# A change to a kernel

A Trainium2 kernel in raw Bass. Each change is traced through the code before it is run; then its result is given, and at the end why.

## The inputs

The reference program's inputs, by name, type and shape:

~~~text
L0_attn_x: float32 [2, 1024, 256]
L0_attn_W_key: float32 [64, 256]
L0_attn_W_value: float32 [64, 256]
L0_attn_W_output: float32 [256, 64]
L0_attn_W_shift: float32 [256, 256]
L0_attn_gate: float32 [256]
L0_attn_time_decay: float32 [64]
L0_attn_time_first: float32 [64]
L0_attn_ln_gamma: float32 [256]
L0_attn_ln_beta: float32 [256]
L0_ffn_W0: float32 [1024, 256]
L0_ffn_bias0: float32 [1024]
L0_ffn_W1: float32 [256, 1024]
L0_ffn_bias1: float32 [256]
L1_attn_Wq: float32 [256, 256]
L1_attn_bq: float32 [256]
L1_attn_Wk: float32 [256, 256]
L1_attn_bk: float32 [256]
L1_attn_Wv: float32 [256, 256]
L1_attn_bv: float32 [256]
L1_attn_Wo: float32 [256, 256]
L1_attn_bo: float32 [256]
L1_ffn_gate_w: float32 [8, 256]
L1_ffn_expert_fc1: float32 [8, 176, 256]
L1_ffn_expert_fc2: float32 [8, 176, 256]
L1_ffn_expert_proj: float32 [8, 256, 176]
L1_ffn_shared_fc1: float32 [704, 256]
L1_ffn_shared_fc2: float32 [704, 256]
L1_ffn_shared_proj: float32 [256, 704]
L1_ffn_shared_gate_w: float32 [1, 256]
~~~

## The kernel

This version passes the check below. Parts that the changes do not touch are left out, as marked.

~~~python
from contextlib import ExitStack
import math
import numpy as np
import concourse.bass as bass
from concourse import mybir
F32, F16 = mybir.dt.float32, mybir.dt.float16
ALU, ACT, AX = mybir.AluOpType, mybir.ActivationFunctionType, mybir.AxisListType
P = 128
B, T, D = 2, 1024, 256
KD = D // P
GT = 4
GW = GT * P
NG = B * T // GW
# ... lines 14 to 21 left out
H = 16
DH = D // H
TT = T // P
HH = H // 2
QH = 4
NQ = B * H // QH
VW = DH + 1
KR = 4 + 3 * DH
KM = 96
QC = T // 512
MU = QH * TT
# ... lines 33 to 63 left out
def block_kernel(nc, x_in, w_in, small_in, rows_in, ident_in, sel_in, order_in, masks_in, alibi_in, out):
    ctx = ExitStack()
    with ctx:
        def sb(name, shape, dt):
            return ctx.enter_context(nc.sbuf_tensor(name, shape, dt))
        def sem(name):
            return ctx.enter_context(nc.semaphore(name))
# ... lines 71 to 86 left out
        x = sb("x", [P, NG * GT, D], F32)
        xTh = sb("xTh", [P, KD, NG * GW], F16)
        xTl = sb("xTl", [P, KD, NG * GW], F16)
# ... lines 90 to 99 left out
        stage_raw = sb("stage", [P, NG * GT * D], F32)
# ... lines 101 to 107 left out
        hT = sb("hT", [P, FC, GW], F16)
        t16 = sb("t16", [P, 2, 2 * D], F16)
        sg = moe_part("sg", [P, 2, GW], F32)
        pr = moe_part("pr", [P, 2, GW], F32)
        u32 = moe_part("u32", [P, 2, GW], F32)
        uh = moe_part("uh", [P, 2, GW], F16)
        ul = moe_part("ul", [P, 2, GW], F16)
# ... lines 115 to 125 left out
        cT = sb("cT", [2 * NR, GW], F16)
# ... lines 127 to 132 left out
        zTh = wkv_part("zTh", [P, 2, KD, GW], F16)
        zTl = wkv_part("zTl", [P, 2, KD, GW], F16)
# ... lines 135 to 138 left out
        ka = wkv_part("ka", [P, GW], F32)
        eg = ka[:, 0:D]
        ev = wkv_part("ev", [P, GW], F32)
        kb = wkv_part("kb", [P, GW], F32)
        wkv = wkv_part("wkv", [P, GW], F32)
        decayw = wkv_part("decayw", [P, GW], F32)
        st32 = wkv_part("st32", [P, GW], F32)
        sth = wkv_part("sth", [P, GW], F16)
        stl = wkv_part("stl", [P, GW], F16)
# ... lines 148 to 153 left out
        vals = att_part("vals", [P, B * 2 * TT * HH * VW], F32)
        vals_by = vals.rearrange("p (m t h c) -> p m t h c", m=B * 2, t=TT, h=HH)
        prob_t = att_part("prob_t", [P, 2, QH * 512], F32).rearrange("p a (j c) -> p a j c", j=QH)
        rest = prob_t.rearrange("p a j c -> p (a j c)")
        p32 = rest[:, 0:2 * GW].rearrange("p (a c) -> p a c", a=2)
        psplit = rest[:, 2 * GW:4 * GW].bitcast(F16).rearrange("p (a h c) -> p a h c", a=2, h=2)
        att = stage_raw[:].rearrange("p (t d) -> p t d", d=QH * DH)
        aTh, aTl = [wh[:, i * KD * GW:(i + 1) * KD * GW].rearrange("p (k c) -> p k c", k=KD) for i in range(2)]
        o32 = t16[:].rearrange("p a b -> p (a b)").bitcast(F32)
        mxs = sb("mxs", [P, MU], F32)
        mneg = sb("mneg", [P, QC, MU // QC], F16)
        vq = hT[:, 1:1 + 2 * TT * QH * VW * 2 // GW + 1, :].rearrange("p a b -> p (a b)").bitcast(F32)[
            :, 0:2 * TT * QH * VW].rearrange("p (a t r) -> p a t r", a=2, t=TT)
        mT = hT[0:MU // QC, 0, :].rearrange("p (a h c) -> p a h c", a=2, h=QC)
# ... lines 168 to 170 left out
        low_banks = [ctx.enter_context(nc.psum_tensor(f"bank{i}", [P, 512], F32)) for i in range(2)]
        mid = ctx.enter_context(nc.psum_tensor("mid", [P, 4, 512], F32))
        bank = [low_banks[0][:], low_banks[1][:]] + [mid[:, i, :] for i in range(4)]
        ybank = ctx.enter_context(nc.psum_tensor("ybank", [P, 2, 512], F32))
        tp = bank[0].bitcast(F16).rearrange("p (k c) -> p k c", k=KD)
        order4 = order[:].unsqueeze(1).to_broadcast([P, GT, NE])
        zth_bank, ztl_bank = [[bank[i].bitcast(F16).rearrange("p (k c) -> p k c", k=KD) for i in pair]
                              for pair in ((1, 2), (3, 1))]
        y_of = [ybank, mid[:, 0:2, :]]
        ath_bank, atl_bank = [bank[i].bitcast(F16).rearrange("p (k c) -> p k c", k=KD) for i in (2, 3)]
        ya = [mid[:, 2:4, :]] * 2 + [ybank] * 2
# ... lines 182 to 190 left out
        x_done = sem("x_done")
# ... lines 192 to 201 left out
        tl_ready = sem("tl_ready")
        xTh_done = sem("xTh_done")
        xTl_done = sem("xTl_done")
# ... lines 205 to 255 left out
        qk_ready = sem("qk_ready")
# ... lines 257 to 261 left out
        scratch_done = [sem(f"scratch_done{i}") for i in range(2)]
        pos_done = sem("pos_done")
        fill_done = sem("fill_done")
        vones_done = sem("vones_done")
        vq_done = sem("vq_done")
        op_in = [sem(f"op_in{i}") for i in range(2)]
        ql_in = [sem(f"ql_in{i}") for i in range(2)]
# ... lines 269 to 288 left out
        op_dram = nc.dram_tensor("scratch_operands", [2, B * 2, KR * HH, T], F16).ap()
        RT_STEPS = 16
        def tokens(g, t=0, n=GW):
            return bass.ds(g * GW + t * P, n)
        def tiles(g, t=0, n=GT):
            return bass.ds(g * GT + t, n)
        def W(parts, col, n, rows_=P):
            return parts[0:rows_, col:col + n]
# ... lines 297 to 304 left out
        def pe_transpose_low(pe, n, ns):
            pe.wait_ge(nl_done, ns + 1)
# ... lines 307 to 311 left out
        def pe_router(pe, ns, g):
            pe.wait_ge(xTl_done, ns + 1)
            for t in range(GT):
                for i, (xs, ws) in enumerate(((xTh, wh), (xTh, wl), (xTl, wh))):
                    for k in range(KD):
                        last = nc.tensor.matmul(bank[0][:, t * NR:(t + 1) * NR], xs[:, k, tokens(g, t, P)],
                                                W(ws, O_RT + k * NR, NR), start=(i == 0 and k == 0),
# ... lines 319 to 325 left out
        def pe_ffn(pe, n, f, g, steps):
            pe.wait_ge(xTh_done, n + 1)
            def hidden(c):
                for k in range(KD):
                    for i, ws in enumerate((wh, wl)):
                        last = nc.tensor.matmul(bank[2 + c % 4], W(ws, O_W0 + k * FF + c * P, P),
                                                xTh[:, k, tokens(g)], start=(k == 0 and i == 0),
                                                stop=(k == KD - 1 and i == 1))
                last.then_inc(h_ready, 1)
            def project(c):
                pe.wait_ge(gelu_done, FC * f + c + 1)
                if c == 0:
                    pe.wait_ge(x_done, n + 1)
                    pe.wait_ge(w_low, 5)
                for t in range(GT):
                    for i, ws in enumerate((wh, wl)):
                        last = nc.tensor.matmul(ybank[:, t // 2, (t % 2) * D:(t % 2 + 1) * D],
                                                hT[:, c, t * P:(t + 1) * P], W(ws, O_W1 + c * D, D),
# ... lines 344 to 347 left out
            for c in range(FC):
# ... lines 349 to 351 left out
                for step in steps.get(c, ()):
# ... lines 353 to 355 left out
        def pe_moe(pe, n, ns, m, g, steps):
            def hidden(c):
                rows_ = P if c < MC - 1 else ML
                for off, bk in ((O_F1, bank[2 + c % 2]), (O_F2, bank[4 + c % 2])):
                    for k in range(KD):
                        for i, (ws, xs) in enumerate(((wh, xTh), (wh, xTl), (wl, xTh))):
                            last = nc.tensor.matmul(bk[0:rows_, :], W(ws, off + k * FM + c * P, rows_),
                                                    xs[:, k, tokens(g)], start=(k == 0 and i == 0),
                                                    stop=(k == KD - 1 and i == 2))
                    if off == O_F1:
# ... lines 366 to 368 left out
                nc.tensor.matmul(bank[1][0:rows_, :], sel[:, c * P:c * P + rows_], cT[:],
                                 start=True, stop=True).then_inc(C_ready, 1)
            def project(c):
                rows_ = P if c < MC - 1 else ML
                pe.wait_ge(ul_done, MC * m + c + 1)
                if c == 0:
                    pe.wait_ge(x_done, n + 1)
                for t in range(GT):
                    for i, (us, ws) in enumerate(((uh, wh), (uh, wl), (ul, wh))):
                        last = nc.tensor.matmul(ybank[:, t // 2, (t % 2) * D:(t % 2 + 1) * D],
                                                us[0:rows_, c % 2, t * P:(t + 1) * P],
                                                W(ws, O_PR + c * D, D, rows_),
# ... lines 381 to 385 left out
            pe.wait_ge(xTl_done, ns + 1)
            pe.wait_ge(cT_done, m + 1)
            for c in range(MC):
# ... lines 389 to 391 left out
                for step in steps.get(c, ()):
                    step(pe)
            project(MC - 1)
        def pe_wkv(pe, b):
# ... lines 396 to 398 left out
            pe.wait_ge(xTl_done, q + 2)
            pe.wait_ge(x_done, n + 1)
            for j in range(2):
                for t in range(GT):
                    for i, (xs, ws) in enumerate(((xTh, wh), (xTh, wl), (xTl, wh))):
                        for k in range(KD):
                            last = nc.tensor.matmul(y_of[j][:, t // 2, (t % 2) * D:(t % 2 + 1) * D],
                                                    xs[:, k, bass.ds((2 * b + 1 - j) * GW + t * P, P)],
                                                    W(ws, O_SH + k * D, D),
                                                    start=(i == 0 and k == 0), stop=(i == 2 and k == KD - 1))
                last.then_inc(sh_ready, 1)
            for parts, banks, done, ready in ((zh, zth_bank, zh_done, zth_ready), (zl, ztl_bank, zl_done, ztl_ready)):
                for j in range(2):
# ... lines 412 to 414 left out
                    for t in range(GT):
                        for k in range(KD):
                            last = nc.tensor.transpose(banks[j][:, k, t * P:(t + 1) * P],
                                                       parts[:, j, t, k * P:(k + 1) * P], ident[:])
                    last.then_inc(ready, 1)
            for j in range(2):
                pe.wait_ge(zTh_done, q + j + 1)
                pe.wait_ge(zTl_done, q + j + 1)
                for off, bk in ((O_WK, bank[4]), (O_WV, bank[5])):
                    for k in range(KD):
                        for i, (ws, zs) in enumerate(((wh, zTh), (wh, zTl), (wl, zTh))):
                            last = nc.tensor.matmul(bk[j * NST:(j + 1) * NST, :], W(ws, off + k * NST, NST),
# ... lines 427 to 429 left out
            pe.wait_ge(xTl_done, q + 2)
# ... lines 431 to 434 left out
            nc.tensor.matmul(bank[1][NST:2 * NST, 0:1], ident32[0:NST, 0:NST], st32[0:NST, GW - 1:GW],
                             start=True, stop=True).then_inc(carry_ready, 1)
            for j in range(2):
# ... lines 438 to 440 left out
                for t in range(GT):
                    for i, (ss, ws) in enumerate(((sth, wh), (sth, wl), (stl, wh))):
                        last = nc.tensor.matmul(y_of[j][:, t // 2, (t % 2) * D:(t % 2 + 1) * D],
                                                ss[rows_, t * P:(t + 1) * P], ws[rows_, O_WO:O_WO + D],
                                                start=(i == 0), stop=(i == 2))
                last.then_inc(y_ready, 1)
                if j == 0:
                    pe.wait_ge(xTl_done, q + 3)
# ... lines 449 to 455 left out
        def act_high_out(act, n, g):
            act.wait_ge(th_ready, n + 1)
            nc.scalar.copy(xTh[:, :, tokens(g)], tp).then_inc(xTh_done, 1)
# ... lines 459 to 464 left out
        def act_weights(act, r, j):
            act.wait_ge(w_in_done[j], 16 * (r + 1))
            nc.scalar.activation(wh[:, bass.ds((RING * r + j) * WCH, WCH)], stage[:, j, :], ACT.Copy,
                                 scale=WS).then_inc(w_high, 1)
        def act_ffn(act, f, steps):
            for c in range(FC):
                act.wait_ge(h_ready, FC * f + c + 1)
                nc.scalar.activation(hT[:, c, :], bank[2 + c % 4], ACT.Gelu, bias=small[:, S_B0 + c:S_B0 + c + 1],
                                     scale=1 / WS).then_inc(gelu_done, 1)
                for step in steps.get(c, ()):
                    step(act)
        def act_moe(act, m, steps):
            for c in range(MC):
                rows_ = P if c < MC - 1 else ML
                act.wait_ge(h1_ready, MC * m + c + 1)
                nc.scalar.activation(sg[0:rows_, c % 2, :], bank[2 + c % 2][0:rows_, :], ACT.Silu,
# ... lines 481 to 483 left out
                for step in steps.get(c, ()):
                    step(act)
        def act_wkv(act, b):
# ... lines 487 to 495 left out
            nc.scalar.activation(ka[:], bank[4], ACT.Exp, scale=-1 / WS).then_inc(ek_done, 1)
            act_high_out(act, n + 2, (q + 2) % NG)
# ... lines 498 to 505 left out
            act_high_out(act, n + 3, (q + 3) % NG)
# ... lines 507 to 509 left out
        def dve_moments(dve, n, g, first=False):
            dve.wait_ge(x_done, 1 if first else n - 2)
# ... lines 512 to 531 left out
        def dve_low(dve, n, ns):
            dve.wait_ge(nh_done, n + 1)
            if not isinstance(ns, int) or ns:
                dve.wait_ge(tl_ready, ns)
            nc.vector.tensor_tensor(nl[:], n32[:], nh[:], ALU.subtract).then_inc(nl_done, 1)
        def dve_low_out(dve, ns, g):
            dve.wait_ge(tl_ready, ns + 1)
            nc.vector.tensor_copy(xTl[:, :, tokens(g)], tp).then_inc(xTl_done, 1)
# ... lines 540 to 543 left out
        def dve_routes(dve, m):
# ... lines 545 to 552 left out
            step(nc.vector.tensor_scalar(lg[:], bank[0][:, 0:GT * NR].rearrange("p (t r) -> p t r", r=NR), 1 / WS,
# ... lines 554 to 587 left out
        def dve_weights(dve, r, j):
            dve.wait_ge(w_high, RING * r + j + 1)
            c = bass.ds((RING * r + j) * WCH, WCH)
            nc.vector.scalar_tensor_tensor(wl[:, c], stage[:, j, :], WS, wh[:, c], ALU.mult,
                                           ALU.subtract).then_inc(w_low, 1)
        def dve_ffn_sum(dve, n, f, g):
            dve.wait_ge(y_ready, n + 1)
            for h in range(2):
                nc.vector.scalar_tensor_tensor(t16[:, h, :].rearrange("p (t d) -> p t d", t=2),
                                               ybank[:, h, :].rearrange("p (t d) -> p t d", t=2), 1 / WS,
                                               row(R_B1, 2), ALU.mult, ALU.add).then_inc(t16_done, 1)
            for h in range(2):
                dve.wait_ge(t16_done, 2 * f + h + 1)
                xs = x[:, tiles(g, 2 * h, 2), :]
                last = nc.vector.scalar_tensor_tensor(xs, t16[:, h, :].rearrange("p (t d) -> p t d", t=2), 0.5, xs,
                                                      ALU.mult, ALU.add)
            last.then_inc(x_done, 1)
        def dve_sum(dve, n, g, factor, y=ybank):
            dve.wait_ge(y_ready, n + 1)
            for h in range(2):
                xs = x[:, tiles(g, 2 * h, 2), :]
                last = nc.vector.scalar_tensor_tensor(xs, y[:, h, :].rearrange("p (t d) -> p t d", t=2), factor, xs,
                                                      ALU.mult, ALU.add)
            last.then_inc(x_done, 1)
        def dve_moe(dve, m, steps):
            for c in range(MC):
# ... lines 614 to 616 left out
                nc.vector.tensor_tensor(pr[0:rows_, c % 2, :], bank[4 + c % 2][0:rows_, :], sg[0:rows_, c % 2, :],
                                        ALU.mult).then_inc(pr_done, 1)
                dve.wait_ge(pr_done, MC * m + c + 1)
                nc.vector.tensor_tensor(u32[0:rows_, c % 2, :], bank[1][0:rows_, :], pr[0:rows_, c % 2, :],
                                        ALU.mult).then_inc(u32_done, 1)
                for step in steps.get(c, ()):
                    step(dve)
        def dve_wkv(dve, b):
            n, q = 4 + 2 * b, 2 * b
            na, nb, ga, gb = n + 2, n + 3, (q + 2) % NG, (q + 3) % NG
# ... lines 627 to 674 left out
            nc.vector.scalar_tensor_tensor(wkv[:], bank[5], 1 / WS, ev[:], ALU.mult, ALU.mult).then_inc(wkv_done, 1)
# ... lines 676 to 680 left out
            nc.vector.tensor_tensor_scan(st32[NST:2 * NST, :], decayw[NST:2 * NST, :], wkv[NST:2 * NST, :],
                                         bank[1][NST:2 * NST, 0:1], ALU.mult, ALU.add).then_inc(st_done, 1)
# ... lines 683 to 686 left out
                if j == 0:
                    dve_skip(dve, nb, 1)
            dve_low(dve, nb, q + 3)
            for j in range(2):
                dve_sum(dve, n + j, 2 * b + j, 1 / WS, y_of[j])
            dve_low_out(dve, q + 3, gb)
        def pool_root(pool, n, src, dst, src_done, dst_done):
            pool.wait_ge(src_done, n + 1)
            nc.gpsimd.tensor_tensor(dst[:], src[:], mhalf[:], ALU.pow).then_inc(dst_done, 1)
        def pool_moe(pool, m, steps):
            for c in range(MC):
                rows_ = P if c < MC - 1 else ML
                pool.wait_ge(uh_done, MC * m + c + 1)
                nc.gpsimd.tensor_tensor(ul[0:rows_, c % 2, :], u32[0:rows_, c % 2, :], uh[0:rows_, c % 2, :],
                                        ALU.subtract).then_inc(ul_done, 1)
                for step in steps.get(c, ()):
                    step(pool)
        STEPS = [(qc, kt) for qc in reversed(range(QC)) for kt in range(4 * (qc + 1))]
        NS = len(STEPS)
        HEAVY = MU // QC
        M_SLOTS = {}
        for v in range(MU):
            slot = 2 + 28 * v // HEAVY if v < HEAVY else 31 + 17 * (v - HEAVY) // HEAVY
            M_SLOTS.setdefault(slot, []).append(v)
        M_OUT = sum(len(vs) for slot, vs in M_SLOTS.items() if slot < QH * (4 * QC + 2))
        HALF = 4 * QC
# ... lines 713 to 719 stand in the diff
                for m in range(KD):
                    o = 2 * i + m
                    if o >= 2:
# ... lines 723 to 763 stand in the diff
            last.then_inc(v_done, 1)
        PLACES = (((0, 2), (1,)), ((0, 1), (2,)))
        def sp_qkv(sp, a, b, j):
            for o in range(4):
                for part, done in ((0, ph_done), (1, pl_done)):
# ... lines 769 to 775 stand in the diff
            op = (qop, kop)[c]
            src = op_dram[c, bass.ds(i, 1), :, q * 512:(q + 1) * 512].rearrange("m (r h) n -> r (m h) n", h=HH)
            sp.dma_start(op[par][0:KR, q, :, :], src[:, par * QH:(par + 1) * QH, :]).then_inc(done, 16)
        def sp_load_upper(sp, i, par):
            sp_load(sp, i, par, 1, 1, op_in[par])
            sp_load(sp, i, par, 0, 1, op_in[par])
        def sp_load_lower(sp, i, par):
            sp_load(sp, i, par, 1, 0, op_in[par])
            sp_load(sp, i, par, 0, 0, ql_in[par])
        def block_of(v):
            return v % HEAVY // GT, GT * (QC - 1 - v // HEAVY) + v % GT
        def pe_max_block(pe, u, par, v):
            j, qt = block_of(v)
            pe.wait_ge(mx_done, MU * u + v + 1)
            dst = mid[:, 2 * (v % 2):2 * (v % 2) + 2, :]
            n = (qt + 1) * P
            for q in range(-(-n // 512)):
                w = min(512, n - q * 512)
                nc.tensor.matmul(dst[:, q, 0:w], qop[par][0:KM, qt // GT, j, (qt % GT) * P:(qt % GT + 1) * P],
                                 kop[par][0:KM, q, j, 0:w], start=True, stop=False, skip_group_check=True)
            nc.tensor.matmul(dst[:, qt // 4, (qt % 4) * P:(qt % 4 + 1) * P], ident[:], masks[:, 0, :],
                             start=False, stop=True, skip_group_check=True).then_inc(s_ready, 1)
        def dve_max_block(dve, u, v):
            qt = block_of(v)[1]
            dve.wait_ge(s_ready, MU * u + v + 1)
            flat = mid[:, 2 * (v % 2):2 * (v % 2) + 2, :].rearrange("p a b -> p (a b)")
            nc.vector.tensor_reduce(mxs[:, v:v + 1], flat[:, 0:(qt + 1) * P], AX.X, ALU.max).then_inc(mx_done, 1)
        def dve_max_end(dve, u, h):
            dve.wait_ge(mx_done, MU * u + (h + 1) * HEAVY + 2)
            if not isinstance(u, int) or u:
                dve.wait_ge(mt_ready, 2 * u - 1 + h)
            nc.vector.tensor_scalar(mneg[:, h, :], mxs[:, h * HEAVY:(h + 1) * HEAVY], -1.0, None,
                                    ALU.mult).then_inc(mneg_done, 1)
        def pe_max_end(pe, u, h):
# ... lines 810 to 815 left out
            nc.tensor.transpose(ybank[0:HEAVY, 1, 0:P // 2].bitcast(F16), mneg[:, h, :], ident[:]).then_inc(mt_ready, 1)
        def act_max_end(act, u, par, h):
            act.wait_ge(mt_ready, 2 * u + h + 1)
            nc.scalar.copy(mT[:, par, h, :], ybank[0:HEAVY, 1, 0:P // 2].bitcast(F16)).then_inc(mT_done, 1)
# ... lines 820 to 823 left out
        def pe_scores(pe, u, par, s, j):
# ... lines 825 to 829 left out
            last = nc.tensor.matmul(bank[e % 2][:, c0:512],
# ... lines 831 to 833 left out
            if diag:
                last = nc.tensor.matmul(bank[e % 2][:, c0:c0 + P], ident[:], masks[:, 1, :], start=False, stop=True,
                                        skip_group_check=True)
            last.then_inc(st_ready, 1)
        def act_exp(act, u, s):
            c0 = span(s)
            act.wait_ge(pv_done, NS * u + s + 1)
            for j in range(QH):
                e = QH * s + j
                act.wait_ge(st_ready, QH * NS * u + e + 1)
                nc.scalar.activation(prob_t[:, s % 2, j, c0:512], bank[e % 2][:, c0:512], ACT.Exp,
                                     scale=1 / SS).then_inc(exp_done, 1)
        def pe_values(pe, u, par, s):
# ... lines 847 to 849 left out
            for j in range(QH):
                last = nc.tensor.matmul(ybank[32 * j:32 * j + VW, 0, c0:512],
                                        vq[:, par, kt, j * VW:(j + 1) * VW],
# ... lines 853 to 855 left out
        def act_out(act, u, i):
            act.wait_ge(pv_done, NS * u + (HALF, NS)[i] + 2)
            nc.scalar.copy(o32, ybank[:, 0, :]).then_inc(o32_done, 1)
        def pe_out(pe, u, i):
            pe.wait_ge(o32_done, 2 * u + i + 1)
            for t in range(GT):
                last = nc.tensor.transpose(ybank[:, 1, t * P:(t + 1) * P], o32[:, t * P:(t + 1) * P], ident32[:])
            last.then_inc(ot_ready, 1)
        def dve_out(dve, u, i):
            dve.wait_ge(ot_ready, 2 * u + i + 1)
            ot = ybank[:, 1, :].rearrange("p (t j c) -> p t j c", t=GT, j=QH)
            nc.vector.reciprocal(rec[:], ot[:, :, :, DH]).then_inc(rec_done, 1)
            dve.wait_ge(rec_done, 2 * u + i + 1)
            dst = att[:, bass.ds(u * TT + (QC - 1 - i) * GT, GT), :].rearrange("p t (j c) -> p t j c", j=QH)
            nc.vector.tensor_tensor(dst, ot[:, :, :, 0:DH], rec[:].unsqueeze(3).to_broadcast([P, GT, QH, DH]),
                                    ALU.mult).then_inc(att_done, 1)
        def pe_unit(pe, u, par, i, nxt=True, steps={}):
            pe.wait_ge(vq_done, u + 1)
            pe.wait_ge(m_in[par][0], 16 * (i + 1))
            for s in range(NS):
                if s == HALF:
                    pe.wait_ge(m_in[par][1], 16 * (i + 1))
                for j in range(QH):
                    pe_scores(pe, u, par, s, j)
                    for v in M_SLOTS.get(QH * s + j, ()) if nxt else ():
                        if v == 0:
                            pe.wait_ge(op_in[1 - par], 48 * (i + par + 1))
                        if v == HEAVY:
                            pe.wait_ge(ql_in[1 - par], 16 * (i + par + 1))
                        pe_max_block(pe, u + 1, 1 - par, v)
# ... lines 886 to 894 left out
                for step in steps.get(s, ()):
# ... lines 896 to 899 left out
        def act_unit(act, u, par, nxt=True, steps={}):
            for s in range(NS):
                act_exp(act, u, s)
                for step in steps.get(s, ()):
# ... lines 904 to 911 left out
        def dve_unit(dve, u, nxt=True):
            if nxt:
                for v in range(HEAVY):
                    dve_max_block(dve, u + 1, v)
                dve_max_end(dve, u + 1, 0)
                for v in range(HEAVY, M_OUT):
                    dve_max_block(dve, u + 1, v)
            dve_out(dve, u, 0)
            if nxt:
                for v in range(M_OUT, MU):
                    dve_max_block(dve, u + 1, v)
# ... lines 923 to 940 left out
        def pe_att_project(pe, a):
            pe.wait_ge(aTh_done, a + 1)
            pe.wait_ge(aTl_done, a + 1)
            pe.wait_ge(x_done, 17 + a)
            for t in range(GT):
                for j, (xs, ws) in enumerate(((aTh, wh), (aTh, wl), (aTl, wh))):
                    for k in range(KD):
                        last = nc.tensor.matmul(ya[a][:, t // 2, (t % 2) * D:(t % 2 + 1) * D], xs[:, k, t * P:(t + 1) * P],
                                                W(ws, O_AO + k * D, D), start=(j == 0 and k == 0),
                                                stop=(j == 2 and k == KD - 1))
            last.then_inc(y_ready, 1)
        def att_rows(b, j):
            return att[:, bass.ds(b * (H // QH) * TT, H // QH * TT), :].rearrange(
                "p (q t) c -> p t q c", t=TT)[:, j * GT:(j + 1) * GT, :, :]
        def quads(v):
            return v[:].rearrange("p t (q c) -> p t q c", c=QH * DH)
        def act_att_high(act, a):
            act.wait_ge(att_done, 2 * NQ // B * (a // 2 + 1) + 1)
# ... lines 959 to 979 left out
        def dve_att_sum(dve, a):
            dve.wait_ge(y_ready, 17 + a)
            if a:
                dve.wait_ge(x_done, 17 + a)
# ... lines 984 to 989 left out
            xs = x[:, tiles(a), :]
            nc.vector.tensor_tensor(xs, xs, n32[:], ALU.add).then_inc(x_done, 1)
        SPLIT = {4: 0, 8: 4, 12: 6, 16: 10, 20: 14}
        def moe_prepare(parts, at):
            return {at + c: [step] for c, step in parts.items()}
        def merged(*lists):
            out = {}
            for steps in lists:
                for c, todo in steps.items():
                    out.setdefault(c, []).extend(todo)
            return out
        def pe_next(n, ns):
            return {3: lambda e: pe_transpose_high(e, n), 5: lambda e: pe_transpose_low(e, n, ns)}
        def act_next(n, g):
            return {1: lambda e: act_round(e, n), 3: lambda e: act_high_out(e, n, g)}
        def dve_next(n, ns, g):
            return {0: lambda e: dve_moments(e, n, g), 1: lambda e: dve_scale(e, n, g),
                    2: lambda e: dve_low(e, n, ns), 5: lambda e: dve_low_out(e, ns, g)}
        def pool_next(n):
            return {0: lambda e: pool_root(e, n, ve, rstd, ve_done, rstd_done)}
        LAST_AT = [1 + 5 * k for k in range(NG - 1)]
        block = ctx.enter_context(nc.Block())
        @block.sync
        def _(sp):
            for j in range(RING):
                sp.dma_start(stage[:, j, :], w_in[:, j * WCH:(j + 1) * WCH]).then_inc(w_in_done[j], 16)
            sp.dma_start(rows[:], rows_in).then_inc(const_done, 16)
            sp.dma_start(sel[:], sel_in).then_inc(const_done, 16)
            sp.dma_start(order[:], order_in).then_inc(const_done, 16)
            sp.dma_start(masks[:], masks_in).then_inc(const_done, 16)
            with sp.Fori(1, NWG) as r:
# ... lines 1021 to 1040 stand in the diff
                for par in range(2):
                    u = 2 * i + par
                    sp.wait_ge(st_ready, QH * (NS * u + HALF))
                    sp_load_upper(sp, i + 1, par)
                    sp_max_row(sp, u + 1, 1 - par, 0)
                    sp.wait_ge(st_ready, QH * NS * (u + 1))
                    sp_load_lower(sp, i + 1, par)
                    sp_max_row(sp, u + 1, 1 - par, 1)
            sp_max_row(sp, NQ - 1, 1, 0)
            sp_max_row(sp, NQ - 1, 1, 1)
            for g in range(NG):
                sp.wait_ge(x_done, 22 + g)
                sp.dma_start(out[g * GW:(g + 1) * GW, :].rearrange("(t p) d -> p t d", p=P),
                             x[:, g * GT:(g + 1) * GT, :]).then_inc(out_done, 16)
            sp.wait_ge(out_done, 16 * NG)
        @block.gpsimd
        def _(pool):
            nc.gpsimd.memset(mhalf[:], -0.5).then_inc(pool_set, 1)
            pool.wait_ge(pool_set, 1)
            with pool.Fori(0, 6) as n:
                pool_root(pool, n, ve, rstd, ve_done, rstd_done)
            with pool.Fori(0, B) as b:
                for j in range(2):
                    pool.wait_ge(zve_done, 2 * b + j + 1)
                    nc.gpsimd.tensor_tensor(zrstd[:, j, :], zve[:, j, :], mhalf[:], ALU.pow).then_inc(zrstd_done, 1)
                for j in range(2):
                    pool_root(pool, 6 + 2 * b + j, ve, rstd, ve_done, rstd_done)
            with pool.Fori(10, 13) as n:
                pool_root(pool, n, ve, rstd, ve_done, rstd_done)
            with pool.Fori(0, NG - 1) as g:
                pool_moe(pool, g, moe_prepare(pool_next(13 + g), 1))
            pool_moe(pool, NG - 1, merged(*[moe_prepare(pool_next(16 + k), at) for k, at in enumerate(LAST_AT)]))
            pool.wait_ge(x_done, 17)
            pool_root(pool, 19, ve, rstd, ve_done, rstd_done)
            nc.gpsimd.memset(kop[0], 1.0).then_inc(fill_done, 1)
            nc.gpsimd.memset(qop[0], 0.0).then_inc(fill_done, 1)
            def pool_values(i, par):
                nc.gpsimd.tensor_copy(vq[:, par, :, :],
                                      vals_by[:, bass.ds(i, 1), :, par * QH:(par + 1) * QH, :].rearrange(
                                          "p m t h c -> p (m t) (h c)")).then_inc(vq_done, 1)
            pool.wait_ge(v_done, NG + 1)
            nc.gpsimd.memset(kop[1], 1.0).then_inc(fill_done, 1)
            nc.gpsimd.memset(qop[1], 0.0).then_inc(fill_done, 1)
            pool.wait_ge(vones_done, 1)
            for par in range(2):
                pool_values(0, par)
            with pool.Fori(0, NQ // 2 - 1) as i:
# ... lines 1088 to 1091 left out
            with pool.Fori(0, NG - 1) as g:
                pool_moe(pool, NG + g, moe_prepare(pool_next(21 + g), 1))
            pool_moe(pool, 2 * NG - 1, {})
        @block.tensor
        def _(pe):
            pe.sem_inc(pv_done, 2)
            pe.wait_ge(early_done, 2 * 16)
            pe_transpose_high(pe, 0)
            pe.wait_ge(w_low, 3)
            with pe.Fori(0, NG - 1) as g:
                pe_ffn(pe, g, g, g, {5: [lambda e: pe_transpose_high(e, g + 1)]})
            def pe_second_high(pe):
                pe.wait_ge(xTl_done, 1)
                pe_transpose_high(pe, 5)
            pe_ffn(pe, 3, 3, 3, {4: [lambda e: pe_transpose_high(e, 4)], 5: [lambda e: pe_transpose_low(e, 4, 0)],
                                 7: [pe_second_high]})
            pe_transpose_low(pe, 5, 1)
            with pe.Fori(0, B) as b:
                pe_wkv(pe, b)
            pe.wait_ge(xTl_done, SPLIT[12])
            with pe.Fori(0, 2) as g:
                pe_ffn(pe, 8 + g, 4 + g, g, {5: [lambda e: pe_transpose_high(e, 10 + g)]})
            pe_ffn(pe, 10, 6, 2, {5: [lambda e: pe_transpose_high(e, 12)],
                                  7: [lambda e: pe_transpose_low(e, 12, SPLIT[12])]})
            pe_ffn(pe, 11, 7, 3, {0: [lambda e: pe_router(e, SPLIT[12], 0)], 7: [lambda e: pe_transpose_routes(e, 0)]})
            pe.wait_ge(const_done, 4 * 16)
            def pe_moe_layer(n0, m0, last):
                s0 = SPLIT[n0]
                with pe.Fori(0, NG - 1) as g:
                    pe_moe(pe, n0 + g, s0 + g, m0 + g, g, merged(
                        moe_prepare(pe_next(n0 + g + 1, s0 + g + 1), 1),
                        {8: [lambda e: pe_router(e, s0 + g + 1, g + 1)],
                         14: [lambda e: pe_transpose_routes(e, m0 + g + 1)]}))
# ... lines 1125 to 1141 stand in the diff
                pe_unit(pe, 2 * i, 0, i)
                pe_unit(pe, 2 * i + 1, 1, i)
            pe_unit(pe, NQ - 2, 0, NQ // 2 - 1)
            pe_unit(pe, NQ - 1, 1, NQ // 2 - 1, nxt=False, steps={
                1: [lambda e: pe_att_high(e, 0)], 2: [lambda e: pe_att_low(e, 0)], 3: [lambda e: pe_att_project(e, 0)],
                5: [lambda e: pe_att_high(e, 1)], 6: [lambda e: pe_att_low(e, 1)], 7: [lambda e: pe_att_project(e, 1)]})
            pe_transpose_high(pe, 20)
            pe_transpose_low(pe, 20, SPLIT[20])
            pe_router(pe, SPLIT[20], 0)
            pe_att_high(pe, 2)
            pe_att_low(pe, 2)
            pe_att_project(pe, 2)
            pe_att_high(pe, 3)
            pe_att_low(pe, 3)
            pe_transpose_routes(pe, NG)
            pe_att_project(pe, 3)
            pe_moe_layer(20, NG, {})
        @block.scalar
        def _(act):
            def load_rows(g, done):
                act.dma_start(x[:, g * GT:(g + 1) * GT, :],
                              x_in[g * GW:(g + 1) * GW, :].rearrange("(t p) d -> p t d", p=P)).then_inc(done, 16)
            load_rows(0, x0_in_done)
            act.dma_start(ident[:], ident_in).then_inc(early_done, 16)
            act.dma_start(small[:], small_in).then_inc(early_done, 16)
            for g in range(1, NG):
# ... lines 1168 to 1176 left out
            def act_next_weights(r):
                return {c: [lambda e, j=j: act_weights(e, r, j)] for j, c in enumerate((0, 2, 4, 6))}
            with act.Fori(0, NG - 1) as g:
                act_ffn(act, g, merged(act_next_weights(g + 1), {
                    3: [lambda e: act_round(e, g + 1)], 6: [lambda e: act_high_out(e, g + 1, g + 1)]}))
            act.wait_ge(const_done, 4 * 16)
            nc.scalar.activation(eg, rows[:, R_G, :], ACT.Exp, scale=-1.0).then_inc(act_set, 1)
            nc.scalar.activation(decay[:], small[:, S_LW:S_LW + 1], ACT.Exp).then_inc(act_set, 1)
            nc.scalar.activation(nu[:], small[:, S_U:S_U + 1], ACT.Exp).then_inc(act_set, 1)
            nc.scalar.activation(bq4[:], small[:, S_BQ:S_BQ + KD], ACT.Copy, scale=SS / math.sqrt(DH)).then_inc(act_set, 1)
            nc.scalar.copy(ident32[:], ident[:]).then_inc(act_set, 1)
            act_ffn(act, 3, merged(act_next_weights(4), {
                2: [lambda e: act_round(e, 4)], 4: [lambda e: act_high_out(e, 4, 0)],
                5: [lambda e: act_round(e, 5)], 7: [lambda e: act_high_out(e, 5, 1)]}))
            act.wait_ge(set_done, 4)
            with act.Fori(0, B) as b:
                act_wkv(act, b)
            with act.Fori(0, 2) as g:
                act_ffn(act, g + 4, {3: [lambda e: act_round(e, g + 10)], 6: [lambda e: act_high_out(e, g + 10, g + 2)]})
            act_ffn(act, 6, {3: [lambda e: act_round(e, 12)], 6: [lambda e: act_high_out(e, 12, 0)]})
            act_ffn(act, 7, {3: [lambda e: act_exp_routes(e, 0)], 7: [lambda e: act_routes_out(e, 0)]})
            def act_moe_layer(n0, m0, last):
                with act.Fori(0, NG - 1) as g:
                    act_moe(act, m0 + g, merged(
                        moe_prepare(act_next(n0 + g + 1, g + 1), 1),
                        {8: [lambda e: act_exp_routes(e, m0 + g + 1)],
# ... lines 1203 to 1211 stand in the diff
                act_unit(act, 2 * i, 0)
                act_unit(act, 2 * i + 1, 1)
            act_unit(act, NQ - 2, 0)
            act_att_high(act, 0)
            act_unit(act, NQ - 1, 1, nxt=False, steps={
                1: [lambda e: act_att_out(e, 0)], 3: [lambda e: act_att_high(e, 1)], 5: [lambda e: act_att_out(e, 1)],
                8: [lambda e: act_round(e, 20)]})
            act_high_out(act, 20, 0)
            act.wait_ge(nl_done, SPLIT[20] + 1)
            act_att_high(act, 2)
            act_att_out(act, 2)
            act_exp_routes(act, NG)
            act_att_high(act, 3)
            act_att_out(act, 3)
            act_routes_out(act, NG)
            act_moe_layer(20, NG, {})
        @block.vector
        def _(dve):
            nc.vector.memset(decayw[:], 1.0).then_inc(set_done, 1)
            dve.sem_inc(x_done, 1)
            dve.sem_inc(mx_done, 2)
            dve.sem_inc(pl_done, 2)
            dve.sem_inc(v_done, 1)
            dve.sem_inc(att_done, 1)
            dve.wait_ge(x0_in_done, 16)
            dve_normalise(dve, 0, 0, first=True)
            for j in range(RING):
                dve_weights(dve, 0, j)
            dve.wait_ge(x_in_done, 16 * (NG - 1))
            dve.wait_ge(const_done, 4 * 16)
            with dve.Fori(0, NG - 1) as g:
# ... lines 1243 to 1270 left out
            dve_skip(dve, 5, 1)
            dve_low(dve, 5, 1)
            dve_ffn_sum(dve, 3, 3, 3)
            dve_low_out(dve, 1, 1)
            with dve.Fori(0, B) as b:
                dve_wkv(dve, b)
            dve.wait_ge(R_done, 6)
            with dve.Fori(0, 2) as g:
                dve_normalise(dve, g + 10, g + 2)
                dve_ffn_sum(dve, 8 + g, 4 + g, g)
            dve_normalise(dve, 12, 0)
            dve_low(dve, 12, SPLIT[12])
            dve_low_out(dve, SPLIT[12], 0)
            dve_ffn_sum(dve, 10, 6, 2)
            dve_routes(dve, 0)
            dve_ffn_sum(dve, 11, 7, 3)
            def dve_moe_layer(n0, m0, last):
                s0 = SPLIT[n0]
                with dve.Fori(0, NG - 1) as g:
                    dve_moe(dve, m0 + g, merged(
                        moe_prepare(dve_next(n0 + g + 1, s0 + g + 1, g + 1), 1),
                        {8: [lambda e: dve_routes(e, m0 + g + 1)]}))
                    dve_sum(dve, n0 + g, g, 0.5 / (WS * US))
                dve_moe(dve, m0 + NG - 1, last)
                dve_sum(dve, n0 + NG - 1, NG - 1, 0.5 / (WS * US))
# ... lines 1296 to 1310 stand in the diff
                dve_unit(dve, 2 * i + 1)
            dve_unit(dve, NQ - 2)
            for a in range(2):
                dve_att_low(dve, a)
                dve_att_out(dve, a)
                dve_att_sum(dve, a)
            dve.wait_ge(x_done, 19)
            dve_normalise(dve, 20, 0)
            dve.wait_ge(atl_ready, 2)
            dve_low(dve, 20, SPLIT[20])
            dve_unit(dve, NQ - 1, nxt=False)
            dve_low_out(dve, SPLIT[20], 0)
            dve_att_low(dve, 2)
            dve_att_out(dve, 2)
            dve_routes(dve, NG)
            dve_att_sum(dve, 2)
            dve_att_low(dve, 3)
            dve_att_out(dve, 3)
            dve_att_sum(dve, 3)
            dve_moe_layer(20, NG, {})
def packed(i):
    def cols(w, chunks):
        return w.reshape(chunks, P, -1).transpose(1, 0, 2).reshape(P, -1)
    by_dim = np.arange(D).reshape(2, HH, DH).transpose(0, 2, 1).reshape(D)
    fc1 = np.concatenate([i["L1_ffn_expert_fc1"].reshape(NE * FE, D), i["L1_ffn_shared_fc1"]], 0).T
# ... lines 1336 to 1368 left out
    scaled = np.tile(slopes, B).astype(np.float64) * SS
# ... lines 1370 to 1372 left out
    alibi = np.zeros((2, 4, B * H, T), np.float16)
# ... lines 1374 to 1377 left out
    alibi = alibi.reshape(2, 4, 2 * B, HH, T).transpose(0, 2, 1, 3, 4).reshape(2, 2 * B, 4 * HH, T)
    return {"x": i["L0_attn_x"].reshape(B * T, D), "w": w, "small": small, "rows": rows, "ident": ident, "sel": sel,
            "order": order, "masks": masks, "alibi": alibi}
def kernel(**inputs):
# ... lines 1382 to 1384 left out
    arrays = {f"in_{k}": np.ascontiguousarray(v) for k, v in packed(inputs).items()}
    args = [nc.dram_tensor(k, a.shape, mybir.dt.from_np(a.dtype), kind="ExternalInput").ap() for k, a in arrays.items()]
    out = nc.dram_tensor("out_x", (B * T, D), F32, kind="ExternalOutput").ap()
    block_kernel(nc, *args, out)
    r = run_bass_kernel_spmd(nc, [arrays], core_ids=[0])
    return r.results[0]["out_x"].reshape(B, T, D)
~~~

## The check

Each version is built for the chip and then run in the instruction-level simulator with its race detector on. The run must end, and the outputs must be finite and agree with the reference within bounds. A version can fail by a data race, a semaphore race, a deadlock, NaN or inf, wrong values, a read of memory that it has not written, or a refusal by the build. The simulator fills memory that was never written with NaN and refuses most reads of bytes that still belong to an earlier tile. The race detector takes semaphore waits and drains, with what follows from them, as order. Queue order serves between TensorE's matmuls and transposes, except in the row-tile case below; on another engine it does not order a compute instruction's write after an earlier compute instruction's read, whatever the distance. It also counts as data races, when nothing orders them, two engines on one PSUM bank and 32-partition quadrant, reads included; two matmuls from different row tiles of one tiling mode into one bank and quadrant; and two Pool instructions in which different Q7 cores both read or both write the same 16 partitions, the cores being counted from each operand's start partition. A wait on an engine's compute instruction covers its earlier compute instructions. Most reads of SBUF or PSUM bytes last written under another tensor's name are refused, padding included.

## Change 1, to the kernel above

~~~diff
--- before.py
+++ after.py
@@ -713,7 +713,21 @@
         def span(s):
             qc, kt = STEPS[s]
             return max(0, kt * P - qc * 512)
-        def pe_qkv(pe, n, ns, a, g):
+        QKV_M = {}
+        for v in range(MU):
+            QKV_M.setdefault(1 + 9 * v // MU, []).append(v)
+        def blocks_after(a, o):
+            return QKV_M.get(5 * (a - NG // B) + o, ())
+        def pe_qkv_blocks(pe, a, o):
+            for v in blocks_after(a, o):
+                if v == 0:
+                    pe.wait_ge(op_in[0], 48)
+                if v == HEAVY:
+                    pe.wait_ge(ql_in[0], 16)
+                pe_max_block(pe, 0, 0, v)
+        def pe_qkv(pe, a):
+            n, ns = 16 + a, SPLIT[16] + a
+            banks = [bank[2], bank[3]] if a < NG // B else [bank[0], bank[1]]
             pe.wait_ge(xTh_done, n + 1)
             pe.wait_ge(xTl_done, ns + 1)
             for i, off in enumerate((O_AQ, O_AK)):
@@ -723,41 +737,48 @@
                         pe.wait_ge(p32_done, 4 * a + o - 1)
                     for k in range(KD):
                         for j, (ws, xs) in enumerate(((wh, xTh), (wh, xTl), (wl, xTh))):
-                            last = nc.tensor.matmul(bank[2 + o % 2], W(ws, off + k * D + m * P, P),
-                                                    xs[:, k, tokens(g)], start=(k == 0 and j == 0),
+                            last = nc.tensor.matmul(banks[o % 2], W(ws, off + k * D + m * P, P),
+                                                    xs[:, k, tokens(a)], start=(k == 0 and j == 0),
                                                     stop=(k == KD - 1 and j == 2))
                     last.then_inc(qk_ready, 1)
+                    pe_qkv_blocks(pe, a, o)
             pe.wait_ge(p32_done, 4 * a + 4)
             pe.wait_ge(v_done, a + 1)
             for t in range(GT):
                 for j, (xs, ws) in enumerate(((xTh, wh), (xTh, wl), (xTl, wh))):
                     for k in range(KD):
-                        last = nc.tensor.matmul(ybank[:, t // 2, (t % 2) * D:(t % 2 + 1) * D], xs[:, k, tokens(g, t, P)],
+                        last = nc.tensor.matmul(ybank[:, t // 2, (t % 2) * D:(t % 2 + 1) * D], xs[:, k, tokens(a, t, P)],
                                                 W(ws, O_AV + k * D, D), start=(j == 0 and k == 0),
                                                 stop=(j == 2 and k == KD - 1))
             last.then_inc(v_ready, 1)
+            pe_qkv_blocks(pe, a, 4)
         def act_qkv(act, a):
             for o in range(4):
                 act.wait_ge(qk_ready, 4 * a + o + 1)
                 act.wait_ge(pl_done, 4 * a + o + 1)
                 q = o < 2
                 m = o % 2
-                nc.scalar.activation(p32[:, o % 2, :], bank[2 + o % 2], ACT.Identity,
+                nc.scalar.activation(p32[:, o % 2, :], bank[(2 if a < NG // B else 0) + o % 2], ACT.Identity,
                                      bias=bq4[:, m:m + 1] if q else small[:, S_BK + m:S_BK + m + 1],
                                      scale=SS / math.sqrt(DH) / WS if q else 1 / WS).then_inc(p32_done, 1)
                 act.wait_ge(p32_done, 4 * a + o + 1)
                 act.wait_ge(scratch_done[o % 2], 48 * (2 * a + o // 2 + 1))
                 nc.scalar.copy(psplit[:, o % 2, 0, :], p32[:, o % 2, :]).then_inc(ph_done, 1)
-        def dve_qkv(dve, a, b, j):
+        def dve_qkv(dve, a):
+            b, j = a // 2, a % 2
             for o in range(4):
+                for v in blocks_after(a, o):
+                    dve_max_block(dve, 0, v)
                 dve.wait_ge(ph_done, 4 * a + o + 1)
                 nc.vector.tensor_tensor(psplit[:, o % 2, 1, :], p32[:, o % 2, :], psplit[:, o % 2, 0, :],
                                         ALU.subtract).then_inc(pl_done, 1)
+            for v in blocks_after(a, 4):
+                dve_max_block(dve, 0, v)
             dve.wait_ge(v_ready, a + 1)
             for t in range(GT):
                 for m in range(2):
                     last = nc.vector.scalar_tensor_tensor(
-                        vals_by[:, bass.ds(2 * b + m, 1), j * GT + t, :, 0:DH].rearrange("p m h c -> p (m h) c"),
+                        vals_by[:, 2 * b + m:2 * b + m + 1, j * GT + t, :, 0:DH].rearrange("p m h c -> p (m h) c"),
                         ybank[:, t // 2, (t % 2) * D + m * P:(t % 2) * D + (m + 1) * P].rearrange(
                             "p (h c) -> p h c", h=HH), 1 / WS,
                         rows[:, R_BV, m * P:(m + 1) * P].rearrange("p (h c) -> p h c", h=HH), ALU.mult, ALU.add)
@@ -769,7 +790,7 @@
                     sp.wait_ge(done, 4 * a + o + 1 + 2 * part)
                     for place in PLACES[o // 2][part]:
                         row0 = (4 + place * DH) * HH
-                        dst = op_dram[o // 2, bass.ds(2 * b + o % 2, 1), row0:row0 + P, j * GW:(j + 1) * GW]
+                        dst = op_dram[o // 2, 2 * b + o % 2:2 * b + o % 2 + 1, row0:row0 + P, j * GW:(j + 1) * GW]
                         sp.dma_start(dst.rearrange("m r n -> r (m n)"),
                                      psplit[:, o % 2, part, :]).then_inc(scratch_done[o % 2], 16)
         def sp_load(sp, i, par, c, q, done):
@@ -1021,20 +1042,24 @@
                 for j in range(RING):
                     sp.wait_ge(w_low, RING * r + j - (RING - 1))
                     sp.dma_start(stage[:, j, :], w_in[:, bass.ds((RING * r + j) * WCH, WCH)]).then_inc(w_in_done[j], 16)
-            sp.wait_ge(x_done, 17)
             for c in range(2):
                 sp.dma_start(op_dram[c, :, 0:4 * HH, :], alibi_in[c]).then_inc(pos_done, 16)
                 sp.sem_inc(scratch_done[c], 48)
-            with sp.Fori(0, B) as b:
+            sp.wait_ge(pos_done, 32)
+            for b in range(B):
                 for j in range(2):
                     sp_qkv(sp, 2 * b + j, b, j)
-            sp.wait_ge(pos_done, 32)
+                if b == 0:
+                    for par in range(2):
+                        sp.wait_ge(scratch_done[par], 48 * (2 * NG // B + 1))
+                    sp.wait_ge(fill_done, 2)
+                    sp_load_upper(sp, 0, 0)
+                    sp_load_lower(sp, 0, 0)
             for par in range(2):
                 sp.wait_ge(scratch_done[par], 48 * (2 * NG + 1))
-            for par in range(2):
-                sp.wait_ge(fill_done, 2 * par + 2)
-                sp_load_upper(sp, 0, par)
-                sp_load_lower(sp, 0, par)
+            sp.wait_ge(fill_done, 4)
+            sp_load_upper(sp, 0, 1)
+            sp_load_lower(sp, 0, 1)
             sp_max_row(sp, 0, 0, 0)
             sp_max_row(sp, 0, 0, 1)
             with sp.Fori(0, NQ // 2 - 1) as i:
@@ -1125,17 +1150,15 @@
                 pe_moe(pe, n0 + NG - 1, s0 + NG - 1, m0 + NG - 1, NG - 1, last)
             pe_moe_layer(12, 0, merged(*[moe_prepare(pe_next(16 + k, SPLIT[16] + k), at)
                                          for k, at in enumerate(LAST_AT)]))
-            pe.wait_ge(xTl_done, SPLIT[16] + 3)
+            pe.wait_ge(x_done, 17)
+            pe_qkv(pe, 0)
             pe_transpose_high(pe, 19)
+            pe_qkv(pe, 1)
             pe_transpose_low(pe, 19, SPLIT[16] + 3)
-            pe.wait_ge(x_done, 17)
-            with pe.Fori(0, NG) as g:
-                pe_qkv(pe, 16 + g, SPLIT[16] + g, g, g)
+            pe.wait_ge(xTl_done, SPLIT[16] + 4)
+            pe_qkv(pe, 2)
+            pe_qkv(pe, 3)
             pe.wait_ge(v_done, NG + 1)
-            pe.wait_ge(op_in[0], 48)
-            pe.wait_ge(ql_in[0], 16)
-            for v in range(MU):
-                pe_max_block(pe, 0, 0, v)
             pe_max_end(pe, 0, 0)
             pe.wait_ge(vones_done, 1)
             with pe.Fori(0, NQ // 2 - 1) as i:
@@ -1203,9 +1226,10 @@
                          MC - 1: [lambda e: act_routes_out(e, m0 + g + 1)]}))
                 act_moe(act, m0 + NG - 1, last)
             act_moe_layer(12, 0, merged(*[moe_prepare(act_next(16 + k, k), at) for k, at in enumerate(LAST_AT)]))
+            act_qkv(act, 0)
             act_round(act, 19)
             act_high_out(act, 19, 3)
-            with act.Fori(0, NG) as a:
+            for a in range(1, NG):
                 act_qkv(act, a)
             act_max_end(act, 0, 0, 0)
             with act.Fori(0, NQ // 2 - 1) as i:
@@ -1296,15 +1320,14 @@
             dve_moe_layer(12, 0, merged(*[moe_prepare(dve_next(16 + k, SPLIT[16] + k, k), at)
                                           for k, at in enumerate(LAST_AT)]))
             dve_normalise(dve, 19, 3)
+            nc.vector.memset(vals.rearrange("p (r c) -> p r c", c=VW)[:, :, DH:VW], 1.0).then_inc(vones_done, 1)
+            dve_qkv(dve, 0)
             dve_low(dve, 19, SPLIT[16] + 3)
+            dve_qkv(dve, 1)
             dve_low_out(dve, SPLIT[16] + 3, 3)
-            nc.vector.memset(vals.rearrange("p (r c) -> p r c", c=VW)[:, :, DH:VW], 1.0).then_inc(vones_done, 1)
-            with dve.Fori(0, B) as b:
-                for j in range(2):
-                    dve_qkv(dve, 2 * b + j, b, j)
+            dve_qkv(dve, 2)
+            dve_qkv(dve, 3)
             for h in range(2):
-                for v in range(h * HEAVY, (h + 1) * HEAVY):
-                    dve_max_block(dve, 0, v)
                 dve_max_end(dve, 0, h)
             with dve.Fori(0, NQ // 2 - 1) as i:
                 dve_unit(dve, 2 * i)
~~~

### Trace

1. The diff, hunk by hunk.
   - Hunk 1: new `QKV_M`, `blocks_after`, `pe_qkv_blocks`. `pe_qkv` takes `a` only, its q/k banks are bank[2],[3] for a<2 and bank[0],[1] for a>=2, and score-max blocks run inside it. `act_qkv` reads the matching banks. `dve_qkv` reduces those blocks and uses integer slices.
   - Hunk 2: `sp_qkv` writes op_dram with integer slices.
   - Hunk 3: SP drops `wait_ge(x_done, 17)`, moves the `pos_done` wait up, unrolls the loop, and loads unit 0's operands after b=0.
   - Hunk 4: PE drops `xTl_done >= SPLIT[16]+3`, moves `x_done 17` up, interleaves the transposes of 19 with qkv, and drops the separate max loop.
   - Hunk 5: ACT runs `act_qkv(0)` before `act_round(19)`.
   - Hunk 6: DVE moves the `vones` memset up, interleaves `dve_low`/`dve_low_out`, and drops the separate reduces.

2. Constants: NG=4, NG//B=2, MU=32, HEAVY=16. The slot is 1+9v//32: v=0..3 in slot 1, v=4..7 in slot 2, and so on to v=29..31 in slot 9. The slot asked for is 5(a-2)+o: a=0 gives -10..-6 and a=1 gives -5..-1, both empty. a=2 gives 0..4 and a=3 gives 5..9. All 32 blocks run once, in order, on PE and DVE alike.

3. Do the max banks collide with q/k results? Blocks write `mid`, banks 2 to 5. a=1 leaves bank[2],[3] to ACT, and PE passes `wait_ge(p32_done, 4 * a + 4)` = 8 before its value matmuls, so ACT's reads are over. Banks 4 and 5 were last read by the MoE on DVE, covered by `pe.wait_ge(x_done, 17)`. For a>=2 ACT reads banks 0 and 1, disjoint from `mid`, and `ybank` is apart. Block v=2 reuses v=0's pair after mx_done 3; with the initial 2, that is v=0's reduce.

4. Bank 0 is also `tp`. Can q of a=2 overwrite a transpose still being read? `pe.wait_ge(xTl_done, SPLIT[16] + 4)` = 14 stands before `pe_qkv(2)`; the 14th increment is DVE's copy of low transpose 19. Bank[1] was last read by DVE's u32 step, before x_done 17. At a=3, o=0 bank[0] returns after p32_done 12.

5. The removed `xTl_done >= 13` guarded bank[0] before `pe_transpose_high(pe, 19)`. `pe_qkv(0)` asks only for 11. The 13th increment is `dve_low_out` for group 18, a step inside the last `dve_moe`, ahead of the `dve_sum` that makes x_done 17. PE waits x_done 17 first, and a wait on an engine's compute instruction covers its earlier compute instructions, so the guard remains. The internal waits of the transposes stand partly in left-out lines; their order high, then low, is kept.

6. Counts on `scratch_done[par]`: 48 by sem_inc; each o makes three DMAs, 48; each parity has two o per a, 96. After a=0,1: 48+192 = 240, and the new wait is 48*(2*4//2+1) = 240. After all four: 432 = 48*9. The Trainium skill's DMA page says only the full increment means that data landed; each total needs every DMA issued so far, and a=2 DMAs are issued only after the wait.

7. Does the early load read op_dram rows still being written? `sp_load(0, 0)` reads m=0, written by b=0 only; b=1 writes m=2,3. The alibi rows are fixed by `sp.wait_ge(pos_done, 32)`, now before everything. SP's dropped x_done wait guarded nothing else printed: op_dram has no earlier user, and the sem_inc only supplies 48.

8. Operands for the blocks: `sp.wait_ge(fill_done, 2)` orders the kop[0]/qop[0] memsets before the loads. Rows KR=52 to 95 hold fill values. op_in[0] gets 3*16 = 48 (both k halves, upper q); ql_in[0] gets 16. v<16 have qt 4..7, needing upper q and k; v=16 waits `ql_in`. The bytes of kop[0] were already being filled beside qkv with no wait between them, so loading there meets no live buffer visible on the page; the exact placement is in left-out lines.

9. Can the engines wait in a circle? PE runs qkv 0, high 19, qkv 1, low 19, then waits xTl 14. ACT runs qkv 0, round, high_out, qkv 1. DVE runs normalise, qkv 0, low 19, qkv 1, low_out. Low needs nh_done 20 from `act_round`, which needs normalise and its place after `act_qkv(0)`; `dve_qkv(1)` gets v_ready 2 before PE reaches low 19.

10. The middle trip a=2: DVE does pl for o=0, then blocks 0..3, which PE issues after o=1's matmuls. They need op_in[0], which SP loads after a=0,1 and Pool's fill; neither depends on a=2. ACT at o=1 needs pl_done 10 = 2+8, present; at o=3 it needs 12, after DVE's blocks. PE at o=2 needs p32_done 9, at o=3 needs 10. The last trip: PE signals v_ready, then blocks 29..31; DVE reduces those first and then waits v_ready. PE's block 31 needs mx_done 32, the reduce of 29, which DVE is doing. No cycle.

11. Does the earlier `vones` memset hit live MoE scratch, if `vals` shares it? DVE's last sum waited y_ready; PE's final project waited ul_done, Pool uh_done, and the uh step follows u32. DVE's own reads of sg and pr are inside that chain through pr_done and u32_done. PE's reads of uh and ul precede y_ready. The normalisation buffers are also used during the last attention units, so sharing with prob_t is not plausible; the allocation lines are left out.

12. Removed op_in waits before the unit loop: they used to follow scratch 432 and so protected psplit, which `act_exp` overwrites as prob_t. `pe_unit` still waits `m_in[par][0]`, issued by `sp_max_row` after SP's 432 wait. The scores, and so ACT's exp, come after all psplit reads; DVE's p32 reads are in the chain by pl_done. Score banks 0 and 1 are free by p32_done 16 in `pe_qkv(3)`.

13. The tail: `pe.wait_ge(v_done, NG + 1)` still precedes `pe_max_end`, which writes ybank. `dve_max_end` waits mx_done 18 and 34, reached after all 32 reduces. kop[1] fill waits v_done 5 and its load waits fill_done 4.

14. Weighing: no fault found. The riskiest new access is PE's write of q into bank[0] at a=2, closed by `pe.wait_ge(xTl_done, SPLIT[16] + 4)`; next is ACT's overwrite of psplit, closed by the m_in wait. A data race through hidden aliasing is the remaining risk. The forecast is a pass.

Verdict before the run: it passes the check (chance of passing: 82 in 100).

### Result

The version passed the check.

## Why change 1 passed

A near version failed with a data race:

~~~text
PsumBankConflict: PSUM bank conflict (core 0): DVE READ(bank0) and the earlier PE WRITE(bank0) both use PSUM bank 0, partitions 0-31, and nothing orders them: the earlier instruction is PE instruction #3212 and engine DVE is only synchronized with PE instructions through #3206.
Prior Instruction I-3041 :  PE Matmult out=[dt.float32@bank0_set:[[512, 128], [1, 512]]] in=[dt.float16@xTh_set+3072:[[4096, 128], [1, 512]], dt.float16@wl_set+18208:[[20000, 128], [1, 128]]] start_tensor_calc=False stop_tensor_calc=True tile_size=(128, 128) tile_position=(0, 0)  update:S[qk_ready]++1
[cut]
~~~

From that version to this one:

~~~diff
--- before.py
+++ after.py
@@ -716,6 +716,5 @@
         QKV_M = {}
         for v in range(MU):
-            QKV_M.setdefault(GT + 2 + 9 * v // MU, []).append(v)
-        QKV_M = {k - GT - 1: vs for k, vs in QKV_M.items()}
+            QKV_M.setdefault(1 + 9 * v // MU, []).append(v)
         def blocks_after(a, o):
             return QKV_M.get(5 * (a - NG // B) + o, ())
@@ -1157,4 +1156,5 @@
             pe_qkv(pe, 1)
             pe_transpose_low(pe, 19, SPLIT[16] + 3)
+            pe.wait_ge(xTl_done, SPLIT[16] + 4)
             pe_qkv(pe, 2)
             pe_qkv(pe, 3)
~~~

The riskiest place is bank[0] at the start of `pe_qkv(pe, 2)`. For a>=2 the q/k results go to `[bank[0], bank[1]]`, and `tp` is a view of bank[0]. Just before, PE issues `pe_transpose_low(pe, 19, SPLIT[16] + 3)` into `tp`, and DVE copies it out only in `dve_low_out(dve, SPLIT[16] + 3, 3)`. The wait inside `pe_qkv(2)` does not cover that copy: it asks for ns + 1 = 10 + 2 + 1 = 13, while the copy makes increment 14. `pe.wait_ge(xTl_done, SPLIT[16] + 4)` asks for exactly 14.

The near version lacks that wait. Its message names a PE Matmult that writes bank0, updates `qk_ready` and reads `xTh_set+3072`: 2048 (k = 1) + 2 × 512, so a = 2, with o even. DVE's read of bank0 follows unordered. The message does not print the DVE instruction; the copy in `dve_low_out` is the likely one.

The message gives the rule: two engines on one PSUM bank and quadrant need an order. The Trainium skill's PSUM page says the chip does not arbitrate such a collision either. The overwrite would also replace transposed values that DVE still has to copy; that effect is not run.

The trace in hindsight. The forecast was right. Step 4 decided it: it asked whether q of a=2 can overwrite a transpose still being read, and closed it with the wait for 14, the line whose absence made the near version fail. Step 1's "Hunk 2" for `sp_qkv` is a miscount: the printed diff has seven hunks and that one is the third. The counts in steps 2 to 13 recompute correctly, among them 240, 432, `mx_done` 32 and `p32_done` 16.

Step 5 relied partly on left-out waits in the transposes, step 8 on the unprinted placement of `kop[0]`, step 11 on a guess ("not plausible") that the normalisation buffers share no bytes with `prob_t`, and step 12 on `sp_max_row` issuing `m_in`. The simulator's pass settles these doubts for its checks only; a chip run is not run.

To carry over. To carry over: when matmul output is moved into a PSUM bank that also serves as a transpose buffer, count which increment the last copy out of that buffer makes, and check that the writer waits for that number and not one less, or for something that covers that copy, as a later compute instruction of the copying engine does (`x_done` 17 in step 5).
